# A change to a kernel

A Trainium2 kernel in raw Bass. Each change is traced through the code before it is run; then its result is given, and at the end why.

## The kernel

This version passes the check below. Parts that the changes do not touch are left out, as marked.

~~~python
import concourse.bass as bass
from concourse import mybir
from contextlib import ExitStack
P = 128
D = 64
J = 8
TILE = P * J
LANES = 128
CH = 4
GROUP = CH * LANES
# ... lines 11 to 22 stand in the diff
AX_X = mybir.AxisListType.X
class Signal:
    def __init__(self, sem):
        self.sem, self.base = sem, 0
    def at(self, n):
        return n + self.base
    def end(self, n):
        self.base += n
def ring_cycle(eng, n, slots, step):
    turns = n // slots
    for g in range(min(slots, n)):
        step(g, g, 0)
    if turns > 1:
        with eng.Fori(1, turns) as turn:
            for s in range(slots):
                step(turn * slots + s, s, turn)
    for g in range(max(turns, 1) * slots, n):
        step(g, g % slots, g // slots)
def not_first(turn):
    return not (isinstance(turn, int) and turn == 0)
class Memory:
    def __init__(self, nc, name):
        self.nc, self.name, self.stack = nc, name, ExitStack()
    def __enter__(self):
        self.stack.__enter__()
        return self
    def __exit__(self, *why):
        return self.stack.__exit__(*why)
    def tile(self, name, shape, dt=fp32):
        return self.stack.enter_context(self.nc.sbuf_tensor(f"{self.name}_{name}", shape, dt))
    def ring(self, name, slots, shape, dt=fp32):
        return [self.tile(f"{name}{s}", shape, dt) for s in range(slots)]
def not_zero(g):
    return not (isinstance(g, int) and g == 0)
def gnn_kernel(nc, x, src, dst, W1, b1, W2, b2, Wg, bg, W3, a3, out):
    N = x.shape[0]
    E = src.shape[0]
    TILES = -(-N // TILE)
    NPAD = TILES * TILE
    LAST_P = (N - (TILES - 1) * TILE) // J
    assert (N - (TILES - 1) * TILE) % J == 0
    GROUPS = -(-E // GROUP)
# ... lines 65 to 71 stand in the diff
    with ExitStack() as ctx:
        def sb(name, shape, dt=fp32):
            return ctx.enter_context(nc.sbuf_tensor(name, shape, dt))
        def ps(name, shape, dt=fp32):
            return ctx.enter_context(nc.psum_tensor(name, shape, dt))
        def signal(name):
            return Signal(ctx.enter_context(nc.semaphore(name)))
        def table(name, rows, width):
            return nc.dram_tensor(name, (rows, width), fp32, kind="Internal").ap()
        h_tab = table("h_tab", NPAD, D)
        y_tab = table("y_tab", NPAD, D)
        x1_tab = table("x1_tab", NPAD, D)
        x2_tab = table("x2_tab", ROWS, D)
        pool_tab = table("pool_tab", ROWS, D)
        hop_tab = [table(f"hop_tab{k}", ROWS, D) for k in range(HOPS)]
        hw_tab = table("hw_tab", NPAD, A)
# ... lines 88 to 93 stand in the diff
            return tab[0:NPAD, :].rearrange("(g p j) d -> g p (j d)", p=P, j=J)[bass.ds(g, 1)].rearrange(
                "g p n -> p (g n)")
        ident = sb("ident", [P, P])
        zeros = sb("zeros", [P, 56 * D])
        eps = sb("eps", [P, 1])
        iota_hi = sb("iota_hi", [P, HI], fp16)
        iota_lo = sb("iota_lo", [P, P], fp16)
        earlier = sb("earlier", [P, CH, GROUP])
        dump = sb("dump", [P, CH])
        w1_sb = sb("w1_sb", [P, D])
# ... lines 104 to 109 left out
        w3_in = sb("w3_in", [P, D])
        w3T = sb("w3T", [D, P])
        a3_sb = sb("a3_sb", [D, 2])
        class Ends:
            def __init__(self, name, dram, row):
                self.dram, self.row = dram, row
                self.col = sb(f"{name}_col", [P, CHUNKS])
                self.gather = sb(f"{name}_gather", [P, CHUNKS], i32)
                self.scatter = sb(f"{name}_scatter", [P, CHUNKS], i32)
# ... lines 119 to 126 stand in the diff
        psum = ps("psum", [P, 8, 512])
        counts_out = psum[:, 4:6, :].rearrange("p b n -> p (b n)")
        counts_in = psum[:, 6:8, :].rearrange("p b n -> p (b n)")
        s_const = signal("s_const")
        s_iota = signal("s_iota")
        s_rows = signal("s_rows")
        s_wts = signal("s_wts")
        s_rowf = signal("s_rowf")
# ... lines 135 to 138 left out
        s_row = [signal(f"s_row{s}") for s in range(R)]
# ... lines 140 to 145 left out
        s_got = [signal(f"s_got{s}") for s in range(R)]
        s_vals = signal("s_vals")
        s_summed = signal("s_summed")
        s_sums = signal("s_sums")
        s_scat = signal("s_scat")
        s_tr = signal("s_tr")
        s_trc = signal("s_trc")
        s_m1 = signal("s_m1")
# ... lines 154 to 159 stand in the diff
        s_lin = signal("s_lin")
        s_leaky = signal("s_leaky")
        s_ex = signal("s_ex")
        s_in = [signal(f"s_in{s}") for s in range(NR)]
        s_out = [signal(f"s_out{s}") for s in range(NR)]
        s_pre = signal("s_pre")
# ... lines 166 to 178 left out
        def passed(pool, n):
            if not isinstance(n, int):
                pool.sem_inc(s_passed.sem, 1)
        def zero_table(eng, tab, done):
            rows, n, at, step, width = ROWS, 0, 0, 56, D
# ... lines 184 to 193 left out
        def bc(ap):
            return ap.unsqueeze(2).to_broadcast([P, ap.shape[1], D])
        def rows3(t, w=D):
            return t[:, :].rearrange("p (j d) -> p j d", d=w)
        with Memory(nc, "prep") as m, nc.Block() as block:
            bits = m.ring("bits", 4, [P, CHUNKS], i32)
            for e, name in ((S, "src"), (T, "dst")):
                e.rows_i = m.tile(f"{name}_rows_i", [GROUPS, CH, LANES], i32)
# ... lines 202 to 228 stand in the diff
                for e in (S, T):
                    whole = FULL // GROUPS
                    sp.dma_start(e.rows_i[:, 0:whole, :], e.dram[0:whole * GROUPS * LANES].rearrange(
                        "(t c m) -> c t m", c=GROUPS, m=LANES)).then_inc(s_rows.sem, 16)
                    more = FULL - whole * GROUPS
                    sp.dma_start(e.rows_i[0:more, whole, :], e.dram[whole * GROUPS * LANES:FULL * LANES].rearrange(
# ... lines 235 to 241 stand in the diff
                sp.dma_start(w2_sb[D:A, 0:D], b2.rearrange("(o n) -> o n", o=1)).then_inc(s_wts.sem, 16)
                sp.dma_start(wg_sb[:, :], Wg).then_inc(s_wts.sem, 16)
                sp.dma_start(bg_pad[D:A, :], bg.rearrange("(o n) -> o n", o=1)).then_inc(s_wts.sem, 16)
                for k in range(2):
                    sp.dma_start(w3_in[k * D:(k + 1) * D, :], W3).then_inc(s_wts.sem, 16)
                    sp.dma_start(w3_sb[k * D:(k + 1) * D, k * (D + 2):k * (D + 2) + D], W3).then_inc(s_wts.sem, 16)
                for k in range(2):
                    sp.dma_start(a3_sb[:, k:k + 1], a3[(1 - k) * D:(2 - k) * D].rearrange(
                        "(p o) -> p o", o=1)).then_inc(s_wts.sem, 16)
                sp.wait_ge(s_dc.sem, s_dc.at(2))
# ... lines 252 to 264 stand in the diff
                        last = pe.transpose(psum[:, n, t * GROUPS:(t + 1) * GROUPS], e.rows_f[:, t, :],
                                            ident[0:GROUPS, 0:GROUPS])
                    last.then_inc(s_pt.sem, 1)
                pe.wait_ge(s_wts.sem, s_wts.at(16 * 12))
                pe.transpose(psum[0:D, 2, 0:A], w2_sb[:, 0:D], ident[0:A, 0:A]).then_inc(s_pt.sem, 1)
                pe.transpose(psum[0:D, 3, 0:P], w3_in[:, :], ident[:, :]).then_inc(s_pt.sem, 1)
                pe.wait_ge(s_trc.sem, s_trc.at(2))
                pe.matmul(psum[0:A, 4, 0:D], w2T[:, :], wg_sb[:, :], start=True, stop=True).then_inc(s_pt.sem, 1)
                pe.matmul(psum[:, 5, 0:2], w3T[:, :], a3_sb[:, :], start=True, stop=True).then_inc(s_pt.sem, 1)
            @block.scalar
            def _(act):
                act.wait_ge(s_pt.sem, s_pt.at(3))
                act.copy(w2T[:, :], psum[0:D, 2, 0:A]).then_inc(s_trc.sem, 1)
                act.wait_ge(s_pt.sem, s_pt.at(4))
                act.copy(w3T[:, :], psum[0:D, 3, 0:P]).then_inc(s_trc.sem, 1)
                act.wait_ge(s_pt.sem, s_pt.at(6))
                for k in range(2):
                    o = k * (D + 2) + D
                    act.copy(w3_sb[k * D:(k + 1) * D, o:o + 2], psum[k * D:(k + 1) * D, 5, 0:2])
            @block.vector
            def _(dve):
                dve.wait_ge(s_rows.sem, s_rows.at(16 * 6))
# ... lines 287 to 293 stand in the diff
                    dve.tensor_copy(e.gather[:, :], psum[:, k, 0:CHUNKS]).then_inc(s_dc.sem, 1)
                    n += 1
                    dve.wait_ge(s_dc.sem, s_dc.at(n))
                    dve.tensor_scalar(bits[0][:, :], e.gather[:, :], 10, 3, ALU.logical_shift_right,
                                      ALU.logical_shift_left)
                    dve.tensor_scalar(bits[1][:, :], e.gather[:, :], 7, None, ALU.bitwise_and)
                    dve.tensor_scalar(bits[2][:, :], e.gather[:, :], 3, P - 1, ALU.logical_shift_right,
                                      ALU.bitwise_and)
                    dve.tensor_tensor(e.to_dump[:, :].rearrange("p (g c) -> p g c", c=CH),
                                      dump[:, :].unsqueeze(1).to_broadcast([P, GROUPS, CH]),
                                      e.col[:, :].rearrange("p (g c) -> p g c", c=CH),
                                      ALU.subtract).then_inc(s_dc.sem, 1)
                    n += 1
                    dve.wait_ge(s_dc.sem, s_dc.at(n))
                    dve.tensor_tensor(bits[3][:, :], bits[0][:, :], bits[1][:, :], ALU.bitwise_or)
                    dve.tensor_copy(e.lo[:, :], bits[2][:, :]).then_inc(s_dc.sem, 1)
                    n += 1
                    dve.wait_ge(s_dc.sem, s_dc.at(n))
# ... lines 312 to 322 stand in the diff
        def table_tile(tab, g):
            n = NPAD if tab.shape[0] >= NPAD else (TILES - 1) * TILE
            return tab[0:n, :].rearrange("(g p j) d -> g p (j d)", p=P, j=J)[bass.ds(g, 1)].rearrange(
                "g p n -> p (g n)")
        def tile_loads(sp, loads, used):
            def step(g, s, turn):
                if not_first(turn):
                    sp.wait_ge(used.sem, used.at(g - NR + 1))
                for tab, ring in loads:
                    if tab is x and isinstance(g, int) and g == TILES - 1:
                        part = x_end.rearrange("(p j) d -> p (j d)", j=J)
                    else:
                        part = table_tile(tab, g)
                    sp.dma_start(ring[s][:, :], part).then_inc(s_in[s].sem, 16)
            ring_cycle(sp, TILES - 1, NR, step)
            step(TILES - 1, (TILES - 1) % NR, (TILES - 1) // NR)
        def tile_stores(act, stores, g, s):
            for tab, ring in stores:
                if tab is out and isinstance(g, int) and g == TILES - 1:
                    act.dma_start(out[(TILES - 1) * TILE:N, :].rearrange("(p j) d -> p (j d)", j=J),
                                  ring[s][0:LAST_P, :]).then_inc(s_out[s].sem, 16)
                else:
                    act.dma_start(table_tile(tab, g), ring[s][:, :]).then_inc(s_out[s].sem, 16)
# ... lines 346 to 351 left out
        def norm_phase(m, hn, loads, stores, resid, before=None, after=None, pool_first=None, zero=(), spare=None,
# ... lines 353 to 362 left out
            with nc.Block() as block:
                @block.sync
                def _(sp):
                    tile_loads(sp, loads, ready)
                @block.gpsimd
                def _(pool):
                    def step(g, s, turn):
                        if pool_first:
                            pool.wait_ge(s_in[s].sem, s_in[s].at(16 * len(loads) * (turn + 1)))
                            if not_first(turn):
                                pool.wait_ge(s_x.sem, s_x.at(g - NR + 1))
                            pool_first(pool, g, s)
                        pool.wait_ge(s_mean.sem, s_mean.at(g + 1))
                        if not_first(turn):
                            pool.wait_ge(s_hn.sem, s_hn.at(g - NR + 1))
                        pool.tensor_tensor(rows3(cen[s]), rows3(resid[s]), bc(mean[s][:, :]),
                                           ALU.add).then_inc(s_cen.sem, 1)
                    ring_cycle(pool, TILES, NR, step)
                @block.vector
                def _(dve):
                    def part_a(g, s, turn):
# ... lines 384 to 389 left out
                        dve.tensor_reduce(rowsum[s][:, :], rows3(resid[s]), AX_X, ALU.add).then_inc(s_sum.sem, 1)
                        dve.wait_ge(s_sum.sem, s_sum.at(g + 1))
                        dve.tensor_scalar(mean[s][:, :], rowsum[s][:, :], -1.0 / D, None,
                                          ALU.mult).then_inc(s_mean.sem, 1)
                    def squares_sum(g, s, turn):
                        dve.wait_ge(s_sqr.sem, s_sqr.at(g + 1))
                        dve.tensor_reduce(sumsq[s][:, :], rows3(sqr[s]), AX_X, ALU.add).then_inc(s_ssq.sem, 1)
                    def part_b(g, s, turn):
# ... lines 398 to 402 left out
                        dve.scalar_tensor_tensor(rows3(hn[s]), rows3(cen[s]), 0.0, bc(rstd[s][:, :]),
                                                 ALU.max, ALU.mult).then_inc(s_hn.sem, 1)
# ... lines 405 to 407 left out
                    def part_c(g, s, turn):
                        hw, as_, _ = project
                        dve.wait_ge(s_t3.sem, s_t3.at(g + 1))
                        dve.tensor_tensor(lin[s][:, :].unsqueeze(2), rows3(hw[s], A)[:, :, D:A],
                                          as_[s][:, :].unsqueeze(2), ALU.add).then_inc(s_lin.sem, 1)
                        dve.wait_ge(s_lin.sem, s_lin.at(g + 1))
                        dve.scalar_tensor_tensor(leaky[s][:, :], lin[s][:, :], SLOPE, lin[s][:, :],
                                                 ALU.mult, ALU.max).then_inc(s_leaky.sem, 1)
                    def part_d(g, s, turn):
                        hw, _, att = project
# ... lines 418 to 420 left out
                        dve.tensor_copy(rows3(att[s], A)[:, :, D:A],
                                        ex[s][:, :].unsqueeze(2)).then_inc(s_ready.sem, 1)
# ... lines 423 to 451 left out
                def _(pe):
                    def step(g, s, turn):
                        pe.wait_ge(s_hn.sem, s_hn.at(g + 1))
                        if not_zero(g):
                            pe.wait_ge(s_trc.sem, s_trc.at(g))
                        for k in range(J // 2):
                            last = pe.transpose(psum[:, 0, k * P:(k + 1) * P], hn[s][:, k * P:(k + 1) * P], ident[:, :])
                        last.then_inc(s_tr.sem, 1)
                        pe.wait_ge(s_trc.sem, s_trc.at(g + 1))
                        if not_zero(g):
                            pe.wait_ge(s_t3.sem, s_t3.at(g))
                        for k in range(J // 2):
                            o = (k % 2) * 2 * (D + 2)
                            last = pe.matmul(psum[:, 1 + k // 2, o:o + 2 * (D + 2)], hT[:, k * P:(k + 1) * P],
                                             w3_sb[:, :], start=True, stop=True)
                        last.then_inc(s_m1.sem, 1)
# ... lines 468 to 470 left out
                def _(act):
# ... lines 472 to 475 left out
                    if spare is not None:
                        width = spare.shape[1]
                        act.dma_start(spare[NPAD:ROWS, :].rearrange("(p r) d -> p (r d)", r=4),
                                      zeros[0:(ROWS - NPAD) // 4, 0:4 * width]).then_inc(s_zero.sem, 16)
# ... lines 480 to 489 left out
                    def products(g, s, turn):
                        hw, as_, _ = project
# ... lines 492 to 494 left out
                        act.copy(hT[:, :], psum[:, 0, :]).then_inc(s_trc.sem, 1)
# ... lines 496 to 498 left out
                        for b in range(2):
                            got_b = psum[:, 1 + b, 0:4 * (D + 2)].rearrange("p (r w) -> p r w", w=D + 2)
                            act.copy(rows3(hw[s], A)[:, 4 * b:4 * b + 4, :], got_b[:, :, 0:A])
                            last = act.copy(as_[s][:, 4 * b:4 * b + 4].unsqueeze(2), got_b[:, :, A:A + 1])
                        last.then_inc(s_t3.sem, 1)
# ... lines 504 to 512 left out
                    def step(g, s, turn):
                        ahead = s + LAG
                        if not isinstance(g, int) or g + LAG < TILES:
                            square(g + LAG, ahead % NR, turn + ahead // NR)
                        if not isinstance(turn, int) or g + 1 < TILES:
                            root(g + 1, (s + 1) % NR, turn)
                        if project:
                            products(g, s, turn)
                            behind(exps, g, s, turn, 1)
                            behind(store, g, s, turn, 2)
                        else:
                            store(g, s, turn)
# ... lines 525 to 548 left out
        def plain_phase(loads, stores, compute, more=()):
            with nc.Block() as block:
                @block.sync
                def _(sp):
                    tile_loads(sp, loads, s_ready)
                @block.vector
                def _(dve):
                    def step(g, s, turn):
                        dve.wait_ge(s_in[s].sem, s_in[s].at(16 * len(loads) * (turn + 1)))
                        if not_first(turn):
                            dve.wait_ge(s_out[s].sem, s_out[s].at(16 * len(stores) * turn))
                        compute(dve, g, s)
                    ring_cycle(dve, TILES, NR, step)
                @block.scalar
                def _(act):
                    def step(g, s, turn):
                        act.wait_ge(s_ready.sem, s_ready.at(g + 1))
                        tile_stores(act, stores, g, s)
                    ring_cycle(act, TILES - 1, NR, step)
                    step(TILES - 1, (TILES - 1) % NR, (TILES - 1) // NR)
                    for s in range(NR):
                        act.wait_ge(s_out[s].sem, s_out[s].at(16 * len(stores) * tiles_of(s)))
# ... lines 571 to 573 left out
        def edge_phase(name, gathers, by, target, width, make=None, mark=False, count=False, zero=()):
# ... lines 575 to 577 left out
            with Memory(nc, name) as m:
# ... lines 579 to 585 left out
                if mark:
                    junk = m.tile("junk", [P, CH, GROUP])
# ... lines 588 to 601 left out
                block = m.stack.enter_context(nc.Block())
# ... lines 603 to 607 left out
                def _(sp):
                    def step(g, s, turn):
                        if not_first(turn):
                            sp.wait_ge(s_same.sem, s_same.at(g - R + 1))
                            if mark:
                                sp.wait_ge(s_snew.sem, s_snew.at(g - R + 1))
                        sp.dma_start(rowb[s][:, :], by.row.rearrange("(g e) -> g e", e=GROUP)[
                            bass.ds(g, 1), :].to_broadcast([P, GROUP])).then_inc(s_row[s].sem, 16)
                    ring_cycle(sp, GROUPS, R, step)
                @block.gpsimd
                def _(pool):
                    def gather(g, s, turn):
# ... lines 620 to 640 left out
                    def step(g, s, turn):
                        ahead = s + AHEAD
                        if not isinstance(g, int) or g + AHEAD < GROUPS:
                            gather(g + AHEAD, ahead % R, turn + ahead // R)
                        scatter(g, s, turn)
# ... lines 646 to 657 left out
                def _(dve):
                    def gather_index(g, s, turn):
                        if not_first(turn):
                            dve.wait_ge(s_got[s].sem, s_got[s].at(16 * NG * turn))
                        for k, (ends, _, _, _) in enumerate(gathers):
                            last = dve.tensor_scalar(g_idx[s][:, k, :], cols(ends.gather, g), 0.0, None, ALU.add)
                        last.then_inc(s_gidx.sem, 1)
                    def equal_ends(g, s, turn):
# ... lines 666 to 668 left out
                        for i in range(CH):
                            last = dve.tensor_scalar(same[s][:, i, :], rowb[s][:, :], col(by.col, g, i), None,
                                                     ALU.is_equal)
                        last.then_inc(s_same.sem, 1)
                    def scatter_index(g, s, turn):
                        if mark:
                            for i in range(CH):
                                last = dve.scalar_tensor_tensor(junk[:, i, :], rowb[s][:, :], col(by.col, g, i),
                                                                earlier[:, i, :], ALU.is_equal, ALU.mult,
                                                                accum_out=n_before[:, i:i + 1])
# ... lines 679 to 715 left out
                    def step(g, s, turn):
                        ahead = s + IDX_AHEAD
                        if not isinstance(g, int) or g + IDX_AHEAD < GROUPS:
                            gather_index(g + IDX_AHEAD, ahead % R, turn + ahead // R)
                        equal_ends(g, s, turn)
                        scatter_index(g, s, turn)
                        if count:
                            one_hots(g)
                        if make:
                            values(g, s, turn)
# ... lines 726 to 751 left out
                def _(pe):
                    def mlp(g, s, turn):
# ... lines 754 to 756 left out
                        for i in range(CH):
                            last = pe.transpose(psum[:, 0, i * P:(i + 1) * P], got[s][:, i, :], ident[:, :])
# ... lines 759 to 936 left out
~~~

## The check

Each version is built for the chip and then run in the instruction-level simulator with its race detector on. The run must end, and the outputs must be finite and agree with the reference within bounds. A version can fail by a data race, a semaphore race, a deadlock, NaN or inf, wrong values, a read of memory that it has not written, or a refusal by the build. The simulator fills memory that was never written with NaN and refuses most reads of bytes that still belong to an earlier tile.

## Change 1, to the kernel above

~~~diff
--- before.py
+++ after.py
@@ -11,12 +11,17 @@
 R = 4
 AHEAD = 2
 IDX_AHEAD = 3
+WC = 5
+WIN = WC * LANES
+BINC = 28
+WR = 4
 NR = 5
 EPS = 1e-5
 SLOPE = 0.2
 HOPS = 3
 fp32 = mybir.dt.float32
 fp16 = mybir.dt.float16
+bf16 = mybir.dt.bfloat16
 i32 = mybir.dt.int32
 ALU = mybir.AluOpType
 ACT = mybir.ActivationFunctionType
@@ -65,7 +70,11 @@
     CHUNKS = GROUPS * CH
     assert GROUPS <= P and E > (CHUNKS - 2) * LANES
     HI = TILES * J
-    ROWS = N + (1 + CH) * LANES
+    EDGES = CHUNKS * LANES
+    assert CHUNKS % BINC == 0 and TILES <= P and TILE == 1024 and E > (CHUNKS - 2) * LANES
+    BINS = CHUNKS // BINC
+    SPARE = N + 2 * LANES
+    ROWS = SPARE + CH * LANES
     FULL = E // LANES
     REST = E - FULL * LANES
     A = D + 1
@@ -88,6 +97,9 @@
         as_tab = table("as_tab", NPAD, 1)
         att_tab = table("att_tab", ROWS, A)
         x_end = table("x_end", TILE, D)
+        src_tile_row = nc.dram_tensor("src_tile_row", (CHUNKS * LANES,), fp32, kind="Internal").ap()
+        src_pairs = nc.dram_tensor("src_pairs", (EDGES, 2), i32, kind="Internal").ap()
+        dst_pairs = nc.dram_tensor("dst_pairs", (EDGES, 2), i32, kind="Internal").ap()
         src_row = nc.dram_tensor("src_row", (CHUNKS * LANES,), fp32, kind="Internal").ap()
         dst_row = nc.dram_tensor("dst_row", (CHUNKS * LANES,), fp32, kind="Internal").ap()
         def tile_of(tab, g):
@@ -119,8 +131,17 @@
                 self.to_dump = sb(f"{name}_to_dump", [P, CHUNKS])
                 self.hi = sb(f"{name}_hi", [P, CHUNKS])
                 self.lo = sb(f"{name}_lo", [P, CHUNKS])
+                self.rel = sb(f"{name}_rel", [P, TILES * WC])
+                self.other = sb(f"{name}_other", [P, TILES * WC], i32)
         S = Ends("src", src, src_row)
         T = Ends("dst", dst, dst_row)
+        base = sb("base", [P, CHUNKS])
+        part = sb("part", [P, 1])
+        tile_id = sb("tile_id", [P, CHUNKS])
+        pairs = sb("pairs", [P, CHUNKS, 2], i32)
+        first_edge = sb("first_edge", [1, 2, P], i32)
+        is_fast = sb("is_fast", [1, 1], i32)
+        iota_jp = sb("iota_jp", [P, J, P], fp16)
         rcnt = sb("rcnt", [P, HI])
         dinv = sb("dinv", [P, HI])
         dinv2 = sb("dinv2", [P, HI])
@@ -154,6 +175,17 @@
         s_m1c = signal("s_m1c")
         s_m2 = signal("s_m2")
         s_gate = signal("s_gate")
+        s_bin = signal("s_bin")
+        s_binld = [signal(f"s_binld{k}") for k in range(2)]
+        s_sort = signal("s_sort")
+        s_bpe = signal("s_bpe")
+        s_tcnt = signal("s_tcnt")
+        s_eqt = signal("s_eqt")
+        s_rank = signal("s_rank")
+        s_base = signal("s_base")
+        s_pos = signal("s_pos")
+        s_place = [signal(f"s_place{s}") for s in range(R)]
+        s_win = [signal(f"s_win{k}") for k in range(2)]
         s_ones = signal("s_ones")
         s_hot = signal("s_hot")
         s_cnt = signal("s_cnt")
@@ -202,27 +234,35 @@
                 e.rows_f = m.tile(f"{name}_rows_f", [GROUPS, CH, LANES])
             @block.gpsimd
             def _(pool):
-                pool.iota(S.rows_i[:, :, :], [[0, CH], [1, LANES]], base=N, channel_multiplier=0).then_inc(s_iota.sem, 1)
-                pool.iota(T.rows_i[:, :, :], [[0, CH], [1, LANES]], base=N, channel_multiplier=0).then_inc(s_iota.sem, 1)
+                pool.iota(S.rows_i[:, :, :], [[0, CH], [1, LANES]], base=N - (GROUPS - 2) * LANES,
+                          channel_multiplier=LANES).then_inc(s_iota.sem, 1)
+                pool.iota(T.rows_i[:, :, :], [[0, CH], [1, LANES]], base=N - (GROUPS - 2) * LANES,
+                          channel_multiplier=LANES).then_inc(s_iota.sem, 1)
                 pool.memset(ident[:, :], 0.0).then_inc(s_const.sem, 1)
                 pool.memset(bg_pad[:, :], 0.0).then_inc(s_const.sem, 1)
                 pool.memset(w3_sb[:, :], 0.0).then_inc(s_const.sem, 1)
                 pool.memset(earlier[:, :, :], 1.0).then_inc(s_const.sem, 1)
                 pool.memset(zeros[:, :], 0.0).then_inc(s_const.sem, 1)
+                pool.iota(iota_jp[:, :, :], [[1, J], [J, P]], base=0, channel_multiplier=0,
+                          allow_small_or_imprecise_dtypes=True).then_inc(s_const.sem, 1)
                 pool.memset(eps[:, :], EPS).then_inc(s_const.sem, 1)
                 pool.iota(iota_hi[:, :], [[1, HI]], base=0, channel_multiplier=0,
                           allow_small_or_imprecise_dtypes=True).then_inc(s_const.sem, 1)
                 pool.iota(iota_lo[:, :], [[1, P]], base=0, channel_multiplier=0,
                           allow_small_or_imprecise_dtypes=True).then_inc(s_const.sem, 1)
-                pool.iota(dump[:, :], [[LANES, CH]], base=N + LANES, channel_multiplier=1,
+                pool.iota(dump[:, :], [[LANES, CH]], base=SPARE, channel_multiplier=1,
                           allow_small_or_imprecise_dtypes=True).then_inc(s_const.sem, 1)
-                pool.wait_ge(s_const.sem, s_const.at(9))
+                pool.wait_ge(s_const.sem, s_const.at(10))
                 pool.affine_select(out=ident[:, :], in_=ident[:, :], compare_op=ALU.not_equal, fill=1.0,
                                    base=0, pattern=[[-1, P]], channel_multiplier=1).then_inc(s_const.sem, 1)
                 for i in range(CH):
                     pool.affine_select(out=earlier[:, i, :], in_=earlier[:, i, :], compare_op=ALU.is_gt, fill=0.0,
                                        base=LANES * i, pattern=[[-1, GROUP]],
                                        channel_multiplier=1).then_inc(s_const.sem, 1)
+            tile_rows_i = m.tile("tile_rows_i", [GROUPS, CH, LANES], i32)
+            tile_rows_f = m.tile("tile_rows_f", [GROUPS, CH, LANES])
+            dst_pair_rows = m.tile("dst_pair_rows", [GROUPS, CH, LANES, 2], i32)
+            tid_i = m.tile("tid_i", [P, CHUNKS], i32)
             @block.sync
             def _(sp):
                 sp.wait_ge(s_iota.sem, s_iota.at(2))
@@ -235,7 +275,7 @@
                         "(c m) -> c m", m=LANES)).then_inc(s_rows.sem, 16)
                     sp.dma_start(e.rows_i[more:more + 1, whole, 0:REST], e.dram[FULL * LANES:E].rearrange(
                         "(c m) -> c m", c=1)).then_inc(s_rows.sem, 16)
-                sp.wait_ge(s_const.sem, s_const.at(9))
+                sp.wait_ge(s_const.sem, s_const.at(10))
                 sp.dma_start(w1_sb[:, :], W1).then_inc(s_wts.sem, 16)
                 sp.dma_start(b1_sb[:, :], b1.rearrange("(p o) -> p o", o=1)).then_inc(s_wts.sem, 16)
                 sp.dma_start(w2_sb[0:D, 0:D], W2).then_inc(s_wts.sem, 16)
@@ -252,13 +292,18 @@
                 for e in (S, T):
                     sp.dma_start(e.row.rearrange("(t c m) -> c t m", c=GROUPS, m=LANES),
                                  e.rows_f[:, :, :]).then_inc(s_rowf.sem, 16)
+                sp.wait_ge(s_bin.sem, s_bin.at(2))
+                sp.dma_start(src_tile_row.rearrange("(t c m) -> c t m", c=GROUPS, m=LANES),
+                             tile_rows_f[:, :, :]).then_inc(s_rowf.sem, 16)
+                sp.dma_start(dst_pairs.rearrange("(t c m) w -> c t (m w)", c=GROUPS, m=LANES),
+                             dst_pair_rows[:, :, :, :].rearrange("c t m w -> c t (m w)")).then_inc(s_rowf.sem, 16)
                 sp.dma_start(x_end.rearrange("(p j) d -> p (j d)", j=J), zeros[:, 0:J * D]).then_inc(s_rowf.sem, 16)
-                sp.wait_ge(s_rowf.sem, s_rowf.at(48))
+                sp.wait_ge(s_rowf.sem, s_rowf.at(80))
                 sp.dma_start(x_end[0:N - (TILES - 1) * TILE, :], x[(TILES - 1) * TILE:N, :]).then_inc(s_rowf.sem, 16)
-                sp.wait_ge(s_rowf.sem, s_rowf.at(64))
+                sp.wait_ge(s_rowf.sem, s_rowf.at(96))
             @block.tensor
             def _(pe):
-                pe.wait_ge(s_const.sem, s_const.at(10))
+                pe.wait_ge(s_const.sem, s_const.at(11))
                 pe.wait_ge(s_dc.sem, s_dc.at(2))
                 for n, e in enumerate((S, T)):
                     for t in range(CH):
@@ -287,7 +332,7 @@
                 for e in (S, T):
                     dve.tensor_copy(e.rows_f[:, :, :], e.rows_i[:, :, :]).then_inc(s_dc.sem, 1)
                 n = 2
-                dve.wait_ge(s_const.sem, s_const.at(14))
+                dve.wait_ge(s_const.sem, s_const.at(15))
                 for k, e in enumerate((S, T)):
                     dve.wait_ge(s_pt.sem, s_pt.at(k + 1))
                     dve.tensor_copy(e.col[:, :], psum[:, k, 0:CHUNKS])
@@ -312,11 +357,251 @@
                     dve.tensor_copy(e.hi[:, :], bits[3][:, :]).then_inc(s_dc.sem, 1)
                     n += 1
                     dve.wait_ge(s_dc.sem, s_dc.at(n))
+                dve.tensor_scalar(tile_rows_i[:, :, :], S.rows_i[:, :, :], 10, None, ALU.logical_shift_right)
+                dve.tensor_scalar(tid_i[:, :], S.gather[:, :], 10, None, ALU.logical_shift_right)
+                dve.tensor_copy(pairs[:, :, 0:1], S.gather[:, :].unsqueeze(2))
+                dve.tensor_copy(pairs[:, :, 1:2], T.gather[:, :].unsqueeze(2))
+                dve.tensor_copy(dst_pair_rows[:, :, :, 0], T.rows_i[:, :, :])
+                dve.tensor_copy(dst_pair_rows[:, :, :, 1], S.rows_i[:, :, :]).then_inc(s_bin.sem, 1)
+                dve.wait_ge(s_bin.sem, s_bin.at(1))
+                dve.tensor_copy(tile_id[:, :], tid_i[:, :])
+                dve.tensor_copy(tile_rows_f[:, :, :], tile_rows_i[:, :, :]).then_inc(s_bin.sem, 1)
                 dve.wait_ge(s_pt.sem, s_pt.at(5))
                 dve.tensor_tensor(w2_sb[:, D:2 * D], psum[0:A, 4, 0:D], bg_pad[:, :], ALU.add)
         s_pt.end(6)
         s_trc.end(2)
+        s_bin.end(2)
+        s_const.end(15)
         s_dc.end(10)
+        counts_m = Memory(nc, "counts")
+        with counts_m as m:
+            edge_b = m.ring("edge_b", 2, [P, BINC * LANES])
+            is_tile = m.ring("is_tile", 2, [P, BINC, LANES], bf16)
+            cnt_step = m.ring("cnt_step", 2, [P, BINC])
+            is_less = m.ring("is_less", 2, [P, BINC * LANES], bf16)
+            less = m.tile("less", [P, 2, BINS])
+            less_step = m.ring("less_step", 2, [P, 2])
+            cnt = m.tile("cnt", [P, CHUNKS])
+            scan = m.ring("scan", 2, [P, CHUNKS])
+            bound = m.tile("bound", [P, 2])
+            before = m.tile("before", [P, P])
+            totals = m.tile("totals", [P, 4])
+            starts = m.tile("starts", [P, 2])
+            clamped = m.tile("clamped", [P, 2])
+            over = m.tile("over", [P, 4])
+            worst = m.tile("worst", [P, 1])
+            worst1 = m.tile("worst1", [1, 1])
+            flag = m.tile("flag", [1, 1])
+            edges_now = m.tile("edges_now", [GROUPS, GROUP])
+            edges_next = m.tile("edges_next", [GROUPS, GROUP])
+            rise = m.tile("rise", [GROUPS, GROUP])
+            with nc.Block() as block:
+                @block.gpsimd
+                def _(pool):
+                    pool.iota(part[:, :], [[0, 1]], base=0, channel_multiplier=1,
+                              allow_small_or_imprecise_dtypes=True).then_inc(s_const.sem, 1)
+                    pool.iota(bound[:, :], [[TILE, 2]], base=0, channel_multiplier=TILE,
+                              allow_small_or_imprecise_dtypes=True).then_inc(s_const.sem, 1)
+                    pool.memset(before[:, :], 1.0).then_inc(s_const.sem, 1)
+                    pool.memset(over[:, :], 0.0).then_inc(s_const.sem, 1)
+                    pool.memset(edges_next[:, :], 1e9).then_inc(s_const.sem, 1)
+                    pool.wait_ge(s_const.sem, s_const.at(5))
+                    pool.affine_select(out=before[:, :], in_=before[:, :], compare_op=ALU.is_gt, fill=0.0,
+                                       base=0, pattern=[[1, P]], channel_multiplier=-1).then_inc(s_const.sem, 1)
+                @block.sync
+                def _(sp):
+                    sp.dma_start(edges_now[:, :], dst_row.rearrange("(p m) -> p m", m=GROUP)).then_inc(s_sort.sem, 16)
+                    sp.wait_ge(s_const.sem, s_const.at(5))
+                    sp.dma_start(edges_next[0:GROUPS - 1, :], dst_row[1:1 + (GROUPS - 1) * GROUP].rearrange(
+                        "(p m) -> p m", m=GROUP)).then_inc(s_sort.sem, 16)
+                    sp.dma_start(edges_next[GROUPS - 1:GROUPS, 0:GROUP - 1], dst_row[1 + (GROUPS - 1) * GROUP:EDGES]
+                                 .rearrange("(p m) -> p m", p=1)).then_inc(s_sort.sem, 16)
+                    def step(b, s, turn, row, before_this):
+                        if not (before_this == 0 and not not_first(turn)):
+                            sp.wait_ge(s_tcnt.sem, s_tcnt.at(before_this + b - 1))
+                        sp.dma_start(edge_b[s][:, :], row.rearrange("(g e) -> g e", e=BINC * LANES)[
+                            bass.ds(b, 1), :].to_broadcast([P, BINC * LANES])).then_inc(s_binld[s].sem, 16)
+                    ring_cycle(sp, BINS, 2, lambda b, s, turn: step(b, s, turn, src_tile_row, 0))
+                    ring_cycle(sp, BINS, 2, lambda b, s, turn: step(b, s, turn, dst_row, BINS))
+                @block.vector
+                def _(dve):
+                    dve.wait_ge(s_const.sem, s_const.at(6))
+                    def count_src(b, s, turn):
+                        dve.wait_ge(s_binld[s].sem, s_binld[s].at(16 * (turn + 1)))
+                        dve.tensor_scalar(is_tile[s][:, :, :].rearrange("p c e -> p (c e)"), edge_b[s][:, :],
+                                          part[:, :], None, ALU.is_equal).then_inc(s_tcnt.sem, 1)
+                        dve.wait_ge(s_tcnt.sem, s_tcnt.at(b + 1))
+                        dve.tensor_reduce(cnt_step[s][:, :], is_tile[s][:, :, :], AX_X, ALU.add).then_inc(s_bin.sem, 1)
+                        dve.wait_ge(s_bin.sem, s_bin.at(b + 1))
+                        dve.tensor_scalar(cnt[:, bass.ds(b * BINC, BINC)], cnt_step[s][:, :], 0.0, None, ALU.add)
+                    def count_dst(b, s, turn):
+                        dve.wait_ge(s_binld[s].sem, s_binld[s].at(16 * (turn + 1) + 16 * (BINS // 2)))
+                        if not (isinstance(b, int) and b < 1):
+                            dve.wait_ge(s_tcnt.sem, s_tcnt.at(BINS + b))
+                        for k in range(2):
+                            last = dve.tensor_scalar(is_less[k][:, :], edge_b[s][:, :], bound[:, k:k + 1], 0.0,
+                                                     ALU.is_lt, ALU.add, accum_out=less_step[s][:, k:k + 1])
+                        last.then_inc(s_tcnt.sem, 1)
+                        dve.wait_ge(s_tcnt.sem, s_tcnt.at(BINS + b + 1))
+                        dve.tensor_scalar(less[:, :, bass.ds(b, 1)], less_step[s][:, :].unsqueeze(2), 0.0, None, ALU.add)
+                    ring_cycle(dve, BINS, 2, count_src)
+                    ring_cycle(dve, BINS, 2, count_dst)
+                    n = BINS
+                    dve.wait_ge(s_sort.sem, s_sort.at(48))
+                    dve.tensor_tensor(rise[:, :], edges_now[:, :], edges_next[:, :], ALU.subtract)
+                    dve.tensor_scalar(scan[0][:, :], cnt[:, :], 0.0, None, ALU.add)
+                    dve.tensor_reduce(totals[:, 0:1], cnt[:, :], AX_X, ALU.add)
+                    dve.tensor_reduce(totals[:, 1:3].unsqueeze(2), less[:, :, :], AX_X, ALU.add).then_inc(s_bin.sem, 1)
+                    n += 1
+                    dve.wait_ge(s_bin.sem, s_bin.at(n))
+                    dve.tensor_reduce(over[0:GROUPS, 2:3], rise[:, :], AX_X, ALU.max)
+                    cur, d = 0, 1
+                    while d < CHUNKS:
+                        a, b = scan[cur], scan[1 - cur]
+                        dve.tensor_scalar(b[:, 0:d], a[:, 0:d], 0.0, None, ALU.add)
+                        dve.tensor_tensor(b[:, d:CHUNKS], a[:, d:CHUNKS], a[:, 0:CHUNKS - d],
+                                          ALU.add).then_inc(s_bin.sem, 1)
+                        n += 1
+                        dve.wait_ge(s_bin.sem, s_bin.at(n))
+                        cur, d = 1 - cur, 2 * d
+                    dve.tensor_tensor(scan[1 - cur][:, :], scan[cur][:, :], cnt[:, :], ALU.subtract)
+                    dve.tensor_scalar(over[:, 0:1], totals[:, 0:1], -float(WIN), None, ALU.add)
+                    dve.scalar_tensor_tensor(over[:, 1:2], totals[:, 2:3], -float(WIN), totals[:, 1:2],
+                                             ALU.add, ALU.subtract)
+                    dve.wait_ge(s_bpe.sem, s_bpe.at(1))
+                    dve.tensor_copy(starts[:, 0:1], psum[:, 0, 0:1])
+                    dve.tensor_copy(starts[:, 1:2], totals[:, 1:2]).then_inc(s_bin.sem, 1)
+                    n += 1
+                    dve.wait_ge(s_bin.sem, s_bin.at(n))
+                    dve.tensor_scalar(base[:, :], scan[1 - cur][:, :], starts[:, 0:1], None, ALU.add)
+                    dve.tensor_scalar(clamped[:, :], starts[:, :], float(EDGES - WIN), None, ALU.min)
+                    dve.tensor_reduce(worst[:, :], over[:, :], AX_X, ALU.max).then_inc(s_bin.sem, 1)
+                    n += 1
+                    dve.wait_ge(s_bpe.sem, s_bpe.at(2))
+                    for k in range(2):
+                        dve.tensor_copy(first_edge[0:1, k, :], psum[0:1, 1, k * P:(k + 1) * P])
+                    dve.tensor_reduce(worst1[:, :], psum[0:1, 1, 2 * P:3 * P], AX_X, ALU.max).then_inc(s_bin.sem, 1)
+                    n += 1
+                    dve.wait_ge(s_bin.sem, s_bin.at(n))
+                    dve.tensor_scalar(flag[:, :], worst1[:, :], 0.0, None, ALU.is_le).then_inc(s_bin.sem, 1)
+                    n += 1
+                    dve.wait_ge(s_bin.sem, s_bin.at(n))
+                    dve.tensor_copy(is_fast[:, :], flag[:, :])
+                    count_steps = n
+                    s_bin.steps = n
+                @block.tensor
+                def _(pe):
+                    pe.wait_ge(s_const.sem, s_const.at(6))
+                    pe.wait_ge(s_bin.sem, s_bin.at(BINS + 1))
+                    pe.matmul(psum[:, 0, 0:1], before[:, :], totals[:, 0:1], start=True, stop=True).then_inc(s_bpe.sem, 1)
+                    steps = (CHUNKS - 1).bit_length()
+                    pe.wait_ge(s_bin.sem, s_bin.at(BINS + 1 + steps + 2))
+                    for k in range(2):
+                        pe.matmul(psum[0:1, 1, k * P:(k + 1) * P], clamped[:, k:k + 1], ident[:, :], start=True, stop=True)
+                    pe.matmul(psum[0:1, 1, 2 * P:3 * P], worst[:, :], ident[:, :], start=True,
+                              stop=True).then_inc(s_bpe.sem, 1)
+        s_const.end(6)
+        s_sort.end(48)
+        for k in range(2):
+            s_binld[k].end(16 * BINS)
+        s_tcnt.end(2 * BINS)
+        s_bin.end(s_bin.steps)
+        s_bpe.end(2)
+        with Memory(nc, "place") as m:
+            tile_b = m.ring("tile_b", R, [P, GROUP])
+            is_mine = m.ring("is_mine", R, [P, GROUP])
+            junk = m.ring("junk", 2, [P, CH, LANES])
+            rank = m.ring("rank", R, [P, CH])
+            base_now = m.ring("base_now", R, [P, CH])
+            place = m.ring("place", R, [P, CH], i32)
+            pair = m.ring("pair", R, [P, CH, 2], i32)
+            windows = m.ring("windows", 2, [P, TILES * WC, 2], i32)
+            own = m.ring("own", 2, [P, TILES * WC])
+            tile_start = m.tile("tile_start", [P, TILES * WC])
+            with nc.Block() as block:
+                @block.sync
+                def _(sp):
+                    def step(g, s, turn):
+                        if not_first(turn):
+                            sp.wait_ge(s_rank.sem, s_rank.at(g - R + 1))
+                        sp.dma_start(tile_b[s][:, :], src_tile_row.rearrange("(g e) -> g e", e=GROUP)[
+                            bass.ds(g, 1), :].to_broadcast([P, GROUP])).then_inc(s_row[s].sem, 16)
+                    ring_cycle(sp, GROUPS, R, step)
+                @block.vector
+                def _(dve):
+                    def step(g, s, turn):
+                        dve.wait_ge(s_row[s].sem, s_row[s].at(16 * (turn + 1)))
+                        if not_first(turn):
+                            dve.wait_ge(s_base.sem, s_base.at(g - R + 1))
+                        dve.tensor_scalar(base_now[s][:, :], base[:, bass.ds(g * CH, CH)], 0.0, None, ALU.add)
+                        dve.tensor_scalar(is_mine[s][:, :], tile_b[s][:, :], part[:, :], None,
+                                          ALU.is_equal).then_inc(s_eqt.sem, 1)
+                        for i in range(CH):
+                            last = dve.scalar_tensor_tensor(junk[s % 2][:, i, :], tile_b[s][:, i * LANES:(i + 1) * LANES],
+                                                            tile_id[:, bass.ds(g * CH + i, 1)], earlier[:, 0, 0:LANES],
+                                                            ALU.is_equal, ALU.mult, accum_out=rank[s][:, i:i + 1])
+                        last.then_inc(s_rank.sem, 1)
+                        dve.wait_ge(s_rank.sem, s_rank.at(g + 1))
+                        if not_first(turn):
+                            dve.wait_ge(s_place[s].sem, s_place[s].at(16 * CH * turn))
+                        dve.tensor_scalar(pair[s][:, :, :], pairs[:, bass.ds(g * CH, CH), :], 0.0, None, ALU.add)
+                        dve.wait_ge(s_base.sem, s_base.at(g + 1))
+                        dve.tensor_tensor(place[s][:, :], psum[:, s, 0:CH], rank[s][:, :], ALU.add).then_inc(s_pos.sem, 1)
+                    ring_cycle(dve, GROUPS, R, step)
+                @block.tensor
+                def _(pe):
+                    def step(g, s, turn):
+                        pe.wait_ge(s_eqt.sem, s_eqt.at(g + 1))
+                        if not_first(turn):
+                            pe.wait_ge(s_pos.sem, s_pos.at(g - R + 1))
+                        for i in range(CH):
+                            last = pe.matmul(psum[:, s, i:i + 1], is_mine[s][:, i * LANES:(i + 1) * LANES],
+                                             base_now[s][:, i:i + 1], start=True, stop=True)
+                        last.then_inc(s_base.sem, 1)
+                    ring_cycle(pe, GROUPS, R, step)
+                @block.gpsimd
+                def _(pool):
+                    pool.iota(tile_start[:, :], [[TILE, TILES], [0, WC]], base=0, channel_multiplier=0,
+                              allow_small_or_imprecise_dtypes=True).then_inc(s_const.sem, 1)
+                    def step(g, s, turn):
+                        pool.wait_ge(s_pos.sem, s_pos.at(g + 1))
+                        passed(pool, g)
+                        for i in range(CH):
+                            pool.indirect_dma_start(src_pairs, bass.IndirectOffsetOnAxis(ap=place[s][:, i:i + 1], axis=0),
+                                                    pair[s][:, i, :], None).then_inc(s_place[s].sem, 16)
+                    ring_cycle(pool, GROUPS, R, step)
+                    for s in range(R):
+                        pool.wait_ge(s_place[s].sem, s_place[s].at(16 * CH * -(-(GROUPS - s) // R)))
+                @block.scalar
+                def _(act):
+                    with act.Fori(0, TILES) as t:
+                        at = act.value_load(first_edge[0:1, 1, bass.ds(t, 1)], min_val=0, max_val=EDGES - WIN)
+                        act.dma_start(windows[1][:, bass.ds(t * WC, WC), :].rearrange("p c w -> p (c w)"),
+                                      dst_pairs[bass.ds(at, WIN), :].rearrange("(p c) w -> p (c w)", c=WC)
+                                      ).then_inc(s_win[1].sem, 16)
+                    act.wait_ge(s_win[1].sem, s_win[1].at(16 * TILES))
+            s_const.end(1)
+            for s in range(R):
+                s_row[s].end(16 * -(-(GROUPS - s) // R))
+                s_place[s].end(16 * CH * -(-(GROUPS - s) // R))
+            with nc.Block() as block:
+                @block.sync
+                def _(sp):
+                    with sp.Fori(0, TILES) as t:
+                        at = sp.value_load(first_edge[0:1, 0, bass.ds(t, 1)], min_val=0, max_val=EDGES - WIN)
+                        sp.dma_start(windows[0][:, bass.ds(t * WC, WC), :].rearrange("p c w -> p (c w)"),
+                                     src_pairs[bass.ds(at, WIN), :].rearrange("(p c) w -> p (c w)", c=WC)
+                                     ).then_inc(s_win[0].sem, 16)
+                    sp.wait_ge(s_win[0].sem, s_win[0].at(16 * TILES))
+                @block.vector
+                def _(dve):
+                    for n, (e, k) in enumerate(((T, 1), (S, 0))):
+                        dve.wait_ge(s_win[k].sem, s_win[k].at(16 * TILES))
+                        dve.tensor_copy(e.other[:, :].unsqueeze(2), windows[k][:, :, 1:2])
+                        dve.tensor_copy(own[k][:, :].unsqueeze(2), windows[k][:, :, 0:1]).then_inc(s_bin.sem, 1)
+                        dve.wait_ge(s_bin.sem, s_bin.at(n + 1))
+                        dve.tensor_tensor(e.rel[:, :], own[k][:, :], tile_start[:, :], ALU.subtract)
+            s_bin.end(2)
         LAG = 2
         def tiles_of(s):
             return -(-(TILES - s) // NR)
~~~

### Trace

1. The hunks in order.
 - Constants: `WC=5`, `WIN=640`, `BINC=28`, `WR=4`, `bf16`.
 - Sizes: `EDGES`, `BINS`, `SPARE=N+256`, `ROWS=SPARE+512` (was N+640).
 - DRAM: `src_tile_row`, `src_pairs`, `dst_pairs`.
 - SBUF: `rel`, `other`, `base`, `part`, `tile_id`, `pairs`, `first_edge`, `is_fast`, `iota_jp`.
 - Semaphores: 16 new.
 - Prep: sloped padding rows, one more `s_const` increment, two more `s_rowf` stores, `s_bin` steps.
 - Counts block: per-tile counts, prefix scan, PSUM banks 0 and 1.
 - Place blocks: ranks, PSUM banks 0 to 3, indirect scatter into `src_pairs`, window loads, `rel`.

2. Sizes. `E > (CHUNKS - 2) * LANES` and `CHUNKS % BINC == 0` make GROUPS a multiple of 7. The input sizes are not printed. E=50000 with N=100000 fits every assertion: GROUPS=98, CHUNKS=392, BINS=14, TILES=98, LAST_P=84, and about 512 edges per tile against WIN=640. These numbers serve below.

3. Padding rows. FULL=390, REST=80, `whole`=3, `more`=96. The iota gives N - 96·128 + 128c + m. Partition 96 keeps N+80..N+127 at t=3, and partition 97 keeps N+128..N+255. Do these hit the dump rows? `dump` now starts at `SPARE`=N+256, so they do not. The largest padding row, 100255, is below NPAD=100352, so tables of NPAD rows still cover it. ROWS-NPAD=416, and the spare store uses 104 partitions of four rows, within 128. The body of `zero_table` is left out, so its split of 416 rows cannot be checked.

4. `s_const`. Five memsets, `iota_jp`, `eps`, two iotas and `dump` make 10. The identity select makes 11, and four `earlier` selects make 15. The waits are 10, 11 and 15, so they match. `iota_jp` reaches 7+8·127=1023, exact in fp16. `s_const.end(15)` shifts only `at()` waits that come later.

5. Prep DVE. `tid_i` and `tile_rows_i` are written, then `dst_pair_rows[..., 1]` increments `s_bin`, and the wait at 1 precedes the reads. Could an earlier op in that run be unfinished? DVE is strict FIFO, and the increment sits on the last engine op. SP waits `s_bin` 2 before storing both row buffers. `s_rowf`: 2 + 2 + `x_end` = 5·16 = 80, then 96. The DVE needs only `s_pt` 2 to get there, and SP has issued all weight loads, so there is no cycle.

6. Count loads. For slot s, load b waits `s_tcnt` at b-1. With b=2 that is 1, meaning the compare of bin 0 has finished reading `edge_b[0]`. The first dst load waits 13, so src bin 12, the last user of slot 0, is done; the second waits 14. A middle one, dst b=6, waits 19, the value after dst bin 4. The last, b=13, waits 26, after bin 11. All correct.

7. `count_src`. `is_tile[s]` is overwritten two bins later; the reduction was waited through `s_bin`. The copy into `cnt` from `cnt_step[s]` precedes the next bin's compare, whose `s_tcnt` increment is waited before that slot is rewritten. `count_dst` waits 16(turn+1)+16·7, matching seven src loads per slot. Before dst bin b it waits BINS+b, so `is_less` and `less_step[s]` from b-1 and b-2 are settled. Bin 0 has no previous user. Each `s_binld` ends at 16·14, as declared.

8. Sort check. `edges_next` is memset before `s_const.at(5)`, which SP waits before loading over it. The last element stays 1e9, finite. Three loads total 48, and DVE waits exactly that. `over` is memset in all four columns under `s_const.at(6)`, so `worst` reads no unwritten byte.

9. Scan. d=1..256 is nine steps, and `(391).bit_length()` is 9. Each step writes the buffer the previous step read and waits between. `s_bin`: 15 at totals, 24 after the scan, 25 at `starts`, 26 at `worst`. PE waits 15 for the first matmul and 26 for the second set, and DVE waits `s_bpe` 1 in between. Does that cycle? `totals` is signalled before the wait, so it does not. `before[k,m]` is 1 for m>k, giving the exclusive sum of earlier tiles. Three `start=True` outputs share bank 1 without accumulating; the Trainium skill's PSUM page says the flag clears bits, not data. DVE reads bank 1 only after `s_bpe` 2, on the last matmul.

10. `first_edge` is written whole, [1,2,128], after `s_bpe` 2. Its values are clamped to 49536 = EDGES-WIN, the `max_val` of both `value_load` calls. The block closes before the next readers.

11. Place ring, R=4. Load g waits `s_rank` at g-3: both readers of the old `tile_b` come at or before that op in FIFO order. DVE waits `s_base` before rewriting `is_mine` and `base_now`. PE waits `s_eqt` g+1, whose op follows the `base_now` write, and `s_pos` g-3 before reusing bank s. At g=96, s=0, turn=24: the row wait is 16·25, `s_place` waits 64·24, and PE waits `s_pos` at 93. All are reachable.

12. Values. `earlier[:,0,0:128]` keeps e<p, so `rank` counts same-tile edges before p in the chunk. Adding `base` for that tile and chunk gives a permutation of 0..50175, because every tile id is at most 97<128. So each row of `src_pairs` is written once. The one-hot products put at most 50176 in fp32.

13. Scatter. `pair[s]` and `place[s]` are rewritten only after the slot's full `16 * CH * turn`. Is `place` covered? Its write follows the same wait. Up to four groups of scatters are in flight onto `src_pairs` with nothing between them. The rows are distinct by step 12, so the bytes do not meet; the skill's DMA page requires unique indices within one DMA, and that holds. Whether the detector takes an indirect destination by actual rows is not shown. Pool finally waits 64·25, 64·25, 64·24, 64·24, which cover 98 groups.

14. Windows. 640 rows as `(p c)` with c=5 give 128 partitions of 10 words, and the destination is 5 columns of 2 words. The 98 loads go to disjoint columns, and only the total 16·98 is awaited, so no intermediate value is trusted. `dst_pairs` was finished in prep. `src_pairs` is read in the next block, after Pool's waits.

15. Last DVE work. `own` is waited through `s_bin` 1 and 2 before the subtraction. `tile_start` was written in the previous block. Its iota gives two pattern dims to a flat [P,490] view; the count is 98·5=490, equal. Nothing printed reads `rel`, `other`, `is_fast` or `iota_jp`, so the output path changes only in padding and dump rows.

16. Space. `counts` adds about 70 KiB and is released. The persistent growth is about 17 KiB. The total cannot be formed from the printed lines. GpSimd touches no PSUM, and no DMA does. VectorE reads one PSUM operand per instruction.

17. Weighing. No printed line yields a fault. The riskiest new access is the set of overlapping indirect writes to `src_pairs`, closed by the distinct positions from `base` plus `rank` in `dve.tensor_tensor(place[s][:, :], psum[:, s, 0:CH], rank[s][:, :], ALU.add)`. Residual risks are the detector's view of those writes, the left-out zeroing code and the flat iota shape. The forecast is a pass.

Verdict before the run: it passes the check (chance of passing: 75 in 100).

### Result

The version failed with a data race.

~~~text
RaceCondition: Single-core race (core 0)
READ(counts_less) without proper synchronization with prior op WRITE(counts_less) which is DVE instruction #113, but this READ is only synchronized with DVE instructions through #112.
Prior Instruction I-377 : DVE TensorScalarPtr out=[dt.float32@counts_less_set:R[DVE_tmp_375][[28, 128], [14, 2]]] in=[dt.float32@counts_less_step1_set:[[2, 128], [1, 2]], 0] op0=AluOpType.add reverse0=False op1=AluOpType.bypass reverse1=False apply_transpose=False is_tensor_scalar_addr=False is_scalar_tensor_tensor=False is_tensor_tensor_scan=False negate_second_output=False 
Current Instruction I-384 : DVE TensorReduce out=[dt.float32@counts_totals_set+1:[[4, 128], [1, 2]]] in=[dt.float32@counts_less_set:[[28, 128], [14, 2], [1, 14]]] op=AluOpType.add axis=AxisListType.X  update:S[s_bin]++1
~~~

## Trying a fix

The message names a READ of `counts_less` by `TensorReduce` I-384 against the WRITE by I-377, DVE #113; DVE is synchronized only through #112. The input `counts_less_step1` marks slot 1, whose last bin is 13 if BINS is 14. In `count_dst` the second compare raises `s_tcnt`, the DVE waits for `BINS + b + 1`, and only then writes `less`, with no increment. A later bin's compare settles earlier writes; nothing follows bin 13. The change's reduction into `totals[:, 1:3]` then reads it. Same-engine order alone is insufficient. The repair needs an increment at or after that write, waited before the reduction, or an explicit drain between the two. The `totals[:, 0:1]` reduction can carry the existing `s_bin` step, and the other reduction can move behind its wait, leaving all counts unchanged. The last `cnt` write is already covered by `count_dst` increments.

~~~diff
--- before.py
+++ after.py
@@ -451,8 +451,8 @@
                     dve.tensor_tensor(rise[:, :], edges_now[:, :], edges_next[:, :], ALU.subtract)
                     dve.tensor_scalar(scan[0][:, :], cnt[:, :], 0.0, None, ALU.add)
-                    dve.tensor_reduce(totals[:, 0:1], cnt[:, :], AX_X, ALU.add)
-                    dve.tensor_reduce(totals[:, 1:3].unsqueeze(2), less[:, :, :], AX_X, ALU.add).then_inc(s_bin.sem, 1)
+                    dve.tensor_reduce(totals[:, 0:1], cnt[:, :], AX_X, ALU.add).then_inc(s_bin.sem, 1)
                     n += 1
                     dve.wait_ge(s_bin.sem, s_bin.at(n))
+                    dve.tensor_reduce(totals[:, 1:3].unsqueeze(2), less[:, :, :], AX_X, ALU.add)
                     dve.tensor_reduce(over[0:GROUPS, 2:3], rise[:, :], AX_X, ALU.max)
                     cur, d = 0, 1
~~~

The awaited `s_bin` increment now comes after the last `less` write and before its reduction. PE's first matmul needs only `totals[:, 0:1]`, which carries that increment. Readers of `totals[:, 1:3]` come after the scan's later awaited increments. Counts and space stay unchanged. The main risk is a second fault in the place blocks, especially how the detector treats several indirect writes to `src_pairs` in flight. That keeps the forecast a moderately confident pass. Chance of passing: 76 in 100.

The patched version passed the check.

The run confirms that an increment after the last `less` write, awaited before its reduction, settles the read; it does not show chip behaviour, as the patched version was not run on a chip. The patch cures the fault with the `s_bin` step and wait that were already there. It gives up no part of the change and leaves every count alone. An increment on the copy in `count_dst`, awaited after the loops, was another place. The scatters into `src_pairs` also passed as they stand.

## Why change 1 failed

The rule comes from the message: a DVE read of bytes that an earlier DVE instruction wrote needs a wait covering that write, or an explicit drain between the two. The Trainium skill's VectorE page agrees that queue order and the DRAIN do not make it safe. Before the change neither `less` nor its reduction existed.

On a chip the harm is unlikely: the same page measured that one intervening DVE op removes the stale read, and three stood here in the failing version. That measurement covered other operand shapes, and this kernel was not run on a chip.

The trace in hindsight. The forecast was wrong. Step 7 checked reuse of `is_tile`, `is_less` and the two step rings, and passed over whether the last writes into `cnt` and `less` are settled. Step 9 then took `s_bin` 15 at `totals` as enough, asking only whether the signal could be reached and never what `dve.tensor_reduce(totals[:, 1:3].unsqueeze(2), less[:, :, :], AX_X, ALU.add)` reads.

Listing the last writer of each input of that reduction, and the wait that covers it, would have found the fault: the only wait between the loops and the reductions, `s_sort.at(48)`, counts DMAs.

Step 17 therefore ranked the indirect writes to `src_pairs` as the riskiest access while an uncovered read stood in the counts block. The patched version keeps those indirect writes and passed. The recount of `s_tcnt`, `s_bin` and the slot waits in steps 6, 7 and 9 holds.

To carry over. When a change adds a DVE loop that collects results into a tile and then reads the whole tile on DVE, check that some wait before that read, in the last trip or after it, covers the last trip's final write, since the waits inside the loop may stop one instruction short of it.
